# A change to a kernel

A Trainium2 kernel in Tile for eight cores. Each change is traced through the code before it is run; then its result is given, and at the end why.

## The inputs

From the reference program:

~~~python
kernel_name = 'mk_decoder_postln_d1_seqx_r4_b1d858'
~~~

The reference program's inputs, by name, type and shape, before any split over the cores:

~~~text
x: bfloat16 [4, 512, 512]
ctx_1024: bfloat16 [4, 512, 256]
L0_attn_W_in: bfloat16 [512, 2048]
L0_attn_conv_kernel: bfloat16 [1024, 1, 4]
L0_attn_conv_bias: bfloat16 [1024]
L0_attn_W_x: bfloat16 [1024, 160]
L0_attn_W_dt: bfloat16 [128, 1024]
L0_attn_b_dt: bfloat16 [1024]
L0_attn_W_out: bfloat16 [1024, 512]
L0_attn_A_log: bfloat16 [1024, 16]
L0_attn_D: bfloat16 [1024]
L0_xattn_Wq: bfloat16 [128, 256]
L0_xattn_bq: bfloat16 [128]
L0_xattn_Wk: bfloat16 [128, 256]
L0_xattn_bk: bfloat16 [128]
L0_ffn_weight: bfloat16 [512, 512]
L0_ffn_bias: bfloat16 [512]
~~~

## The kernel

This version passes the check below. Parts that the changes do not touch are left out, as marked.

~~~python
import numpy as np
from concourse import mybir
import concourse.bass as bass
from concourse.replica_groups import CoreAddress, logical_to_physical_core_id, get_dma_mask_from_physical
A = mybir.AluOpType
F = mybir.ActivationFunctionType
AX = mybir.AxisListType
POOL = mybir.EngineType.Pool
BF = mybir.dt.bfloat16
F32 = mybir.dt.float32
F16 = mybir.dt.float16
MAGIC = 12582912.0
# ... lines 13 to 31 left out
    to = logical_to_physical_core_id(base + target_rank, arm.node_id_4)
# ... lines 33 to 48 left out
class Plan:
    HOP = 0.15
    PEN = {"V": 8.0, "G": 2.0}
    def __init__(self, caps):
        self.ops, self.wr, self.rd, self.caps = [], {}, {}, caps
    def add(self, eng, cost, fn, r=(), w=(), due=0.0, lat=0.0, at=0.0, after=()):
        o = Op()
        o.engs = eng if isinstance(eng, dict) else {eng: cost}
        o.fn, o.due, o.lat, o.at = fn, due, lat, at
        o.bufs = [b for b in {id(b): b for b in (*r, *w) if isinstance(b, Buf)}.values()]
        deps = {id(d): d for d in after}
        for t in r:
            k = id(t) if isinstance(t, Buf) else t
            if k in self.wr:
                deps[id(self.wr[k])] = self.wr[k]
            self.rd.setdefault(k, []).append(o)
        for t in w:
            k = id(t) if isinstance(t, Buf) else t
            for d in self.rd.get(k, []) + ([self.wr[k]] if k in self.wr else []):
                if d is not o:
                    deps[id(d)] = d
            self.wr[k], self.rd[k] = o, []
        o.deps = list(deps.values())
        for b in o.bufs:
            b.users += 1
        o.end = None
        self.ops.append(o)
        return o
    def run(self):
# ... lines 78 to 82 left out
        while pend:
# ... lines 84 to 90 left out
            while progress:
                progress = False
                for e in free:
# ... lines 94 to 119 left out
                    o.end = o.fin + o.lat
# ... lines 121 to 132 left out
            if not cand:
                raise RuntimeError("plan is stuck %r" % [(o.fn.__code__.co_firstlineno, o.due, [b.tag for b in o.bufs if not b.held], [d.fn.__code__.co_firstlineno for d in o.deps if d.end is None]) for o in pend[:40]])
            now = min(cand)
        for o in order:
# ... lines 137 to 139 left out
            o.fn(o.eng)
        return order
def kernel(tc, ins, outs):
    nc = tc.nc
    V, S, G, T, SP = nc.vector, nc.scalar, nc.gpsimd, nc.tensor, nc.sync
    x, ctx = ins["x"], ins["ctx_1024"]
    NJ = 4
    ET = mybir.EngineType
    EN = {"V": V, "G": G}
    with tc.sbuf_pool(name="cst", bufs=1) as cp, tc.sbuf_pool(name="wrk", bufs=2) as wp, \
            tc.psum_pool(name="ps", bufs=1) as pp, tc.tile_pool(name="dr", bufs=1, space=bass.MemoryType.DRAM) as dp, \
            tc.manual_schedule(engines={ET.PE, ET.DVE, ET.Activation, ET.Pool}):
        caps = dict(d1=3, gen=2, yp=1, op=1, E=4, b=3, t1=2, so=3, qe=2, qo=2, p_=2, yz=2, mt=2, wf=1, pe=1, pn=1,
                    wT=1, wqz=1, atT=1, fA=1, fC=1, bA=1, bB=2, zs=2, zq=1, o3=1)
        P = Plan(caps)
        def PS(tag, shape=(128, 512), dt=F32):
            return Buf(tag, lambda: pp.tile(list(shape), dt, name=tag, tag=tag, bufs=caps[tag]))
        def SB(tag, shape, dt=BF):
            return Buf(tag, lambda: wp.tile(list(shape), dt, name=tag, tag=tag, bufs=caps[tag]))
        x_rows = cp.tile([128, 4, 512], BF, name="x_rows", tag="sxr")
        w_ih = cp.tile([128, 4, 512], BF, name="w_ih", tag="swin")
# ... lines 161 to 167 stand in the diff
        ck = cp.tile([128, 4, 4], BF, name="ck")
# ... lines 169 to 174 stand in the diff
        SP.dma_start(out=w_dt[:], in_=ins["L0_attn_W_dt"][:, :])
        bdt = cp.tile([1, 512], BF, name="bdt")
        SP.dma_start(out=bdt[:], in_=ins["L0_attn_b_dt"].rearrange("(o e) -> o e", o=1))
        alog = cp.tile([128, 4, 16], BF, name="alog")
        SP.dma_start(out=alog[:], in_=ins["L0_attn_A_log"].rearrange("(p j) n -> p j n", j=4))
        SP.dma_start(out=x_rows[:, 2:4, :], in_=X[:, 2:4, :])
        SP.dma_start(out=w_ig[:], in_=W[:, :, 1, bass.ds(half * 512, 512)])
        dvec = cp.tile([128, 4], BF, name="dvec")
        SP.dma_start(out=dvec[:], in_=ins["L0_attn_D"].rearrange("(p j) -> p j", j=4))
        w_out = cp.tile([128, 4, 512], BF, name="w_out")
        SP.dma_start(out=w_out[:], in_=ins["L0_attn_W_out"].rearrange("(p j) h -> p j h", j=4))
        fw = cp.tile([128, 4, 512], BF, name="fw")
        c_sb = cp.tile([128, 4, 256], BF, name="c_sb")
# ... lines 188 to 190 left out
        def late_loads(e):
            SP.dma_start(out=c_sb[:], in_=ctx[0].rearrange("(a p) c -> p a c", p=128))
            SP.dma_start(out=wq[:, 0, :], in_=ins["L0_xattn_Wq"][:, :])
            SP.dma_start(out=wq[:, 1, :], in_=ins["L0_xattn_Wk"][:, :])
            SP.dma_start(out=bqk[:, 0:1], in_=ins["L0_xattn_bq"].rearrange("(p o) -> p o", o=1))
            SP.dma_start(out=bqk[:, 1:2], in_=ins["L0_xattn_bk"].rearrange("(p o) -> p o", o=1))
            SP.dma_start(out=fw[:], in_=ins["L0_ffn_weight"].rearrange("(a p) d -> p a d", p=128))
            SP.dma_start(out=fb[:], in_=ins["L0_ffn_bias"][:].partition_broadcast(128))
        for t, tm in dict(x0=3.0, w_ih=5.3, ck=3.4, cb=3.4, w_x=6.0, w_dt=6.5, alog=6.7, x1=7.5, w_ig=9.0, w_out=10.5).items():
            P.add("DMA_" + t, 0.01, lambda e: None, w=[t], at=tm)
        idn = cp.tile([128, 128], BF, name="idn")
        G.memset(idn[:], 0.0)
        G.affine_select(out=idn[:], in_=idn[:], compare_op=A.not_equal, fill=1.0, base=0,
                        pattern=[[-1, 128]], channel_multiplier=1)
        idh = cp.tile([128, 128], BF, name="idh")
        G.tensor_scalar(idh[:], idn[:], 0.5, 0.0, A.mult, A.add)
        idf = cp.tile([128, 128], F16, name="idf")
        G.tensor_scalar(idf[:], idn[:], 1.0, 0.0, A.mult, A.add)
        onb = cp.tile([128, 128], BF, name="onb")
        V.memset(onb[:], 1.0)
        junk_w = cp.tile([128, 128], BF, name="junk_w")
        V.memset(junk_w[:], 0.0)
        eps = cp.tile([128, 1], F32, name="eps")
        V.memset(eps[:], EPS)
        ones = cp.tile([1, 256], BF, name="ones")
        V.memset(ones[:], 1.0)
        hid = cp.tile([128, 4, 516], BF, name="hid", tag="shid")
        V.memset(hid[:, :, 0:3], 0.0)
# ... lines 219 to 223 left out
        S.preload_act_table_set("silu_and_others")
        hA = S.partition_id() % 2
        gat = [nc.dram_tensor("gat0", [128, 8, 512], BF), cp.tile([128, 8, 512], BF, name="gat1")]
        pdt = [cp.tile([128, 256], BF, name=f"pdt{t}") for t in range(2)]
        rdt = [cp.tile([128, 256], BF, name=f"rdt{t}") for t in range(2)]
        pbc = [cp.tile([32, 256], BF, name=f"pbc{t}") for t in range(2)]
# ... lines 230 to 233 left out
        rcv = [t[:] for t in rdt + rbc + ryo + gat]
        xT = [cp.tile([128, 2, 2, 256], BF, name=f"xT{t}") for t in range(2)]
        diag = cp.tile([128, 4, 5, 128], BF, name="diag")
        cbf = cp.tile([128, 4], F32, name="cbf")
        hs = [cp.tile([128, 4, 2, 128], BF, name=f"hs{t}") for t in range(2)]
        Wh = w_ih[:].rearrange("p k (e j) -> p k j e", j=4)
# ... lines 240 to 247 left out
        Be = [cp.tile([128, 16, 128], BF, name=f"Be{t}") for t in range(2)]
        Cb = [cp.tile([128, 2, 16, 128], BF, name=f"Cb{t}") for t in range(2)]
        dB = [[cp.tile([128, 4, 128], BF, name=f"dB{t}_{q}") for q in range(4)] for t in range(2)]
        wu = [cp.tile([128, 4, 128], BF, name=f"wu{t}") for t in range(2)]
        bcs = [cp.tile([32, 256], BF, name=f"bcs{t}") for t in range(2)]
        bc_d = [dp.tile([2, 16, 128], BF, name=f"bc_d{t}") for t in range(2)]
        bb_d = [dp.tile([16, 128], BF, name=f"bb_d{t}") for t in range(2)]
        bcT = [cp.tile([128, 64], F32, name=f"bcT{t}") for t in range(2)]
        gT = [cp.tile([128, 128], BF, name=f"gT{t}") for t in range(2)]
        gb = [cp.tile([128, 128], BF, name=f"gb{t}") for t in range(2)]
        carry = [cp.tile([128, 16], BF, name=f"carry{j}") for j in range(NJ)]
        tmp0 = [cp.tile([128, 16], BF, name=f"tmp{j}") for j in range(NJ)]
        wT = Buf("wT", lambda: cp.tile([128, 4, 512], BF, name="wT", tag="sxr"))
        wqz = Buf("wqz", lambda: cp.tile([128, 4, 512], BF, name="wqz", tag="swin"))
        ctxT = [cp.tile([128, 512], BF, name=f"ctxT{c}") for c in range(2)]
        wqT = [cp.tile([128, 2, 128], BF, name=f"wqT{c}") for c in range(2)]
# ... lines 264 to 270 stand in the diff
                    pt = PS("gen", (128, 1024), BF)
                    def tr(e, kk=kk, pt=pt):
                        ptv = pt[:, 0:512].rearrange("p (k c) -> p k c", k=2)
                        for k in range(2):
                            for a in range(2):
                                T.transpose(ptv[:, k, a * 128:a * 128 + 128],
                                            x_rows[:, th * 2 + a, (kk * 2 + k) * 128:(kk * 2 + k) * 128 + 128], idn[:])
                    def ev(e, kk=kk, pt=pt):
                        ptv = pt[:, 0:512].rearrange("p (k c) -> p k c", k=2)
                        if e == "V":
                            V.tensor_copy(xT[th][:, kk], ptv)
                        else:
                            S.activation(xT[th][:, kk], ptv, F.Copy)
# ... lines 284 to 295 stand in the diff
            def hidden(th, j, due):
                t0 = th * 256
                hp = PS("d1" if not th else "gen")
# ... lines 299 to 305 stand in the diff
                def mm(e):
                    for k in range(4):
                        T.matmul(dst()[:, off:off + 256], diag[:, j, k, :], hid[:, j, t0 + k:t0 + k + 256], start=(k == 0), stop=(k == 3))
                return mm
            def silu(th, j, src, off):
                return lambda e: S.activation(hs[th][:, j].rearrange("p a k -> p k a"),
                                              src()[:, off:off + 256].rearrange("p (k a) -> p k a", a=2), F.Silu, bias=cbf[:, j:j + 1])
            def send_x(th, due):
                def fn(e):
                    for arm in tc.SwitchCoreId([POOL], n=128):
                        kw, m = route(arm, (arm.logical % 8) ^ 1)
# ... lines 317 to 354 stand in the diff
                        T.transpose(tp[:, a * 32:a * 32 + 32], bcs[th][:, a * 128:a * 128 + 128], idn[0:32, 0:32])
                P.add("PE", 0.15, tr, r=[f"bcs{th}"], w=[tp], due=due + 0.2)
                P.add("V", 0.13, lambda e: V.tensor_copy(bcT[th][:], tp[:, 0:64]), r=[tp], w=[f"bcT{th}"], due=due + 0.3)
                for q in range(4):
                    def mk(e, q=q):
                        EN[e].tensor_tensor(dB[th][q][:], idn[:].unsqueeze(1).to_broadcast([128, 4, 128]),
                                            bcT[th][:, 32 + q * 4:36 + q * 4].unsqueeze(2).to_broadcast([128, 4, 128]), A.mult)
                    P.add({"V": 0.6, "G": 0.99} if not th else {"G": 0.99, "V": 0.6}, 0, mk, r=[f"bcT{th}"], w=[f"dB{th}{q}"], due=due + 1 + q * 2)
                pr = cp.tile([128, 16], F32, name=f"pr{th}")
                gs = cp.tile([128, 1], F32, name=f"gs{th}")
                def gm(e):
                    V.tensor_tensor(pr[:], bcT[th][:, 0:16], bcT[th][:, 16:32], A.mult)
                    V.tensor_reduce(gs[:], pr[:], AX.X, A.add)
                    V.tensor_scalar(gT[th][:], idn[:], gs[:, 0:1], None, A.mult)
                P.add("V", 0.6, gm, r=[f"bcT{th}"], w=[f"gT{th}"], due=due + 7)
                gp = PS("gen")
                P.add("PE", 0.11, lambda e: T.matmul(gp[:, 0:128], onb[:], gT[th][:], start=True, stop=True), r=[f"gT{th}"], w=[gp], due=due + 7.5)
                P.add("V", 0.2, lambda e: V.tensor_copy(gb[th][:], gp[:, 0:128]), r=[gp], w=[f"gb{th}"], due=due + 8)
                P.add({"G": 1.11, "V": 0.34}, 0,
                      lambda e: EN[e].tensor_tensor(wu[th][:], u[th][:, :, 0, :], gb[th][:].unsqueeze(1).to_broadcast([128, 4, 128]), A.mult),
                      r=[f"gb{th}"] + [f"u{th}{j}" for j in range(NJ)], w=[f"wu{th}"], due=due + 9)
            def softplus(th, j0, n, due):
# ... lines 377 to 390 stand in the diff
                    S.activation(mt[:, 0:c], mt[:, 0:c], F.Exp, scale=-1.0)
                    S.activation(mt[:, 0:c], mt[:, 0:c], F.Ln, bias=1.0)
                P.add("A", 0.6 + 0.65 * n, ae, r=[dps, "lnexp"], w=[mt], due=due + 0.5)
                dc = dcat[th]
                def fin(e):
                    V.scalar_tensor_tensor(dc[:, js, 0:2, :], dps[:, 0:c].rearrange("p (j a k) -> p j a k", a=2, k=128), 0.0,
                                           mt[:, 0:c].rearrange("p (j a k) -> p j a k", a=2, k=128), A.max, A.add)
                P.add("V", 0.07 + 0.27 * n, fin, r=[dps, mt], w=[f"de{th}{j}" for j in range(j0, j0 + n)], due=due + 1)
                def fin2(e):
                    E_ = EN[e]
                    E_.tensor_tensor(dc[:, js, 2, :], dc[:, js, 0, :], dc[:, js, 1, :], A.add)
# ... lines 402 to 414 stand in the diff
                def tr(e):
                    for jj in range(n):
                        T.transpose(tp[:, jj * 128:jj * 128 + 128], u[th][:, j0 + jj, 1, :], idn[:])
# ... lines 418 to 430 stand in the diff
                hidden(1, j, 13.0 + j)
                P.add("PE", 0.5, conv(1, j, 0, (lambda j=j: cv1.t[:, j // 2, :]), (j % 2) * 256), r=[f"diag{j}", f"hid{j}0", f"hid{j}1"] + ([cv1] if j else []),
                      w=[cv1], due=13.5 + j)
            E, B_, SO, DS, Q, Y, Z, OP = {}, {}, {}, {}, {}, {}, {}, {}
            ex_last = {}
            E2P = (5, 7, 9, 11, 13)
            def thj(g):
                return g // 8, g // 2 % 4, g % 2
            def unit_a(g, after=()):
                th, j, h = thj(g)
                hs_ = slice(h * 8, h * 8 + 8)
                d = D(g)
                E[g] = SB("E", (128, 3, 8, 128))
                e2 = g in E2P
                for n in range(8):
                    o = P.add("A", 0.374 if e2 else 0.507, lambda e, n=n: S.activation(
                        E[g][:, 0:2, n, :] if e2 else E[g][:, :, n, :], dcat[th][:, j, 0:2] if e2 else dcat[th][:, j], F.Exp,
                        scale=aneg[:, j, h * 8 + n:h * 8 + n + 1]),
                              r=[f"d{th}{j}", f"de{th}{j}", "aneg", "lnexp"] + ([E[g]] if n else []), w=[E[g]] if n == 0 else [], due=d + n * 0.1, after=after)
                    ex_last.setdefault(g, []).append(o)
                if e2:
                    def ep(e):
                        G.tensor_tensor(E[g][:, 2, :, 1:128], E[g][:, 0, :, 1:128], E[g][:, 1, :, 1:128], A.mult)
                        G.memset(E[g][:, 2, :, 0:1], 0.0)
                    P.add("G", 2.2, ep, r=[E[g]], w=[f"E2{g}"], due=d + 3.5, after=ex_last[g])
# ... lines 456 to 462 stand in the diff
                    P.add("V", 0.09, lambda e: V.tensor_tensor(tmp0[j][:], a20[:, j, :], carry[j][:], A.mult),
                          r=["a20", f"carry{j}0", f"carry{j}1"], w=[f"tmp{j}"], due=d + 3)
                SO[g] = SB("so", (128, 8, 128))
                DS[g] = [PS("d1") for _ in range(2)]
                for q in range(2):
                    cs = slice(h * 8 + q * 4, h * 8 + q * 4 + 4)
                    P.add("PE", 0.43, lambda e, q=q, cs=cs: T.matmul(DS[g][q][:], uT[th][:, j, :], dB[th][h * 2 + q][:], start=True, stop=False),
                          r=[f"uT{th}{j}", f"dB{th}{h * 2 + q}"], w=[DS[g][q]], due=d + 3.5)
                for q in range(2):
                    cs = slice(h * 8 + q * 4, h * 8 + q * 4 + 4)
                    def dm(e, q=q, cs=cs):
                        if th:
                            T.matmul(DS[g][q][:].rearrange("p (n k) -> p n k", k=128)[:, :, 0], idn[:], tmp0[j][:, cs], start=False, stop=False)
                        T.matmul(DS[g][q][:], idn[:], t1[:, q * 4:q * 4 + 4], start=False, stop=True)
                    P.add("PE", 0.45, dm, r=[t1, DS[g][q]] + ([f"tmp{j}"] if th else []), w=[DS[g][q]], due=d + 4.1)
                    def sc(e, q=q):
                        V.tensor_tensor_scan(SO[g][:, q * 4:q * 4 + 4].rearrange("p n k -> p (n k)"),
                                             E[g][:, 2, q * 4:q * 4 + 4].rearrange("p n k -> p (n k)"), DS[g][q][:], 0.0, A.mult, A.add)
                    P.add("V", 1.12, sc, r=[DS[g][q], E[g]] + ([f"E2{g}"] if e2 else []) + ([SO[g]] if q else []), w=[SO[g]], due=d + 4.5)
            def unit_b(g):
                th, j, h = thj(g)
                hs_ = slice(h * 8, h * 8 + 8)
                d = D(g)
                Q[g] = [SB("qe", (128, 8, 128)), SB("qo", (128, 8, 128))]
                P.add({"G": 2.07, "V": 0.6}, 0, lambda e: EN[e].tensor_tensor(Q[g][1][:], SO[g][:], Cb[th][:, 1, hs_], A.mult),
                      r=[SO[g], f"Cb{th}"], w=[Q[g][1]], due=d + 7.0)
                p_ = SB("p_", (128, 8, 128))
                def pf(e):
                    if th:
                        V.tensor_tensor(p_[:, :, 0], E[g][:, 0, :, 0], carry[j][:, hs_], A.mult)
# ... lines 493 to 495 left out
                    V.tensor_tensor(p_[:, :, 1:128], E[g][:, 0, :, 1:128], SO[g][:, :, 0:127], A.mult)
                P.add("V", 0.7, pf, r=[SO[g], E[g]] + ([f"carry{j}{h}"] if th else []), w=[p_] + ([] if th else [f"carry{j}{h}"]), due=d + 7.0)
                P.add("V", 0.6, lambda e: V.tensor_tensor(Q[g][0][:], p_[:], Cb[th][:, 0, hs_], A.mult), r=[p_, f"Cb{th}"], w=[Q[g][0]], due=d + 7.5)
                i = g // 2
                if h == 0:
                    Y[i] = PS("yp")
                y = Y[i]
                def ym(e):
                    if h == 0:
                        T.matmul(y[:, 0:256], diag[:, j, 4, :], hsf(th, j), start=True, stop=False)
                        T.matmul(y[:, 0:128], idn[:], wu[th][:, j, :], start=False, stop=False)
                    for a in range(2):
                        for n in range(8):
                            T.matmul(y[:, a * 128:a * 128 + 128], idn[:], Q[g][a][:, n], start=False, stop=(h == 1 and n == 7 and a == 1))
                P.add("PE", 1.4, ym, r=[Q[g][0], Q[g][1], f"diagD{j}", f"hs{th}{j}", f"wu{th}"] + ([y] if h else []), w=[y], due=d + 9.0)
                if h:
                    Z[i] = SB("yz", (128, 256))
                    P.add("V", 0.34, lambda e: V.tensor_tensor(Z[i][:], y[:, 0:256], Gt[:, j, th].rearrange("p a k -> p (a k)"), A.mult),
                          r=[y, f"Gt{j}"], w=[Z[i]], due=d + 10.0)
                    if j == 0:
                        OP[th] = PS("op", (128, 4, 2, 128))
                        def xi_(e):
                            for b in range(2):
                                T.matmul(OP[th][:, 2 * b:2 * b + 2], idh[:], xT[th][:, b].rearrange("p k (t a) -> p k a t", a=2), start=True, stop=False)
                        P.add("PE", 0.8, xi_, r=[Z[i], f"xT{th}0", f"xT{th}1"], w=[OP[th]], due=d + 10.0)
                    def om(e):
                        for hb in range(4):
                            T.matmul(OP[th][:, hb].rearrange("p a k -> p (a k)"), w_out[:, j, hb * 128:hb * 128 + 128], Z[i][:],
                                     start=False, stop=(j == NJ - 1 and hb % 2 == 1))
                    P.add("PE", 0.8, om, r=[Z[i], "w_out", OP[th]], w=[OP[th]], due=d + 10.5)
            for g in range(3):
                unit_a(g)
            bd = D(3) - 0.5
            o_sl = P.add("A", 1.28, lambda e: S.preload_act_table_set("silu_and_others"), r=["lnexp"], w=["silu2"], due=bd,
                         after=ex_last[0] + ex_last[1] + ex_last[2] + [o for o in P.ops if "A" in o.engs])
            silus = []
            for j in range(NJ):
                gp = PS("gen")
                def gm(e, j=j, gp=gp):
                    for t in range(2):
                        for k in range(4):
                            T.matmul(gp[:, t * 256:t * 256 + 256], Wg[:, k, j, :], xT[t][:, k // 2, k % 2], start=(k == 0), stop=(k == 3))
                P.add("PE", 1.2, gm, r=["w_ig", "xT00", "xT01", "xT10", "xT11"], w=[gp], due=(bd - 4 if j < 2 else bd + 1), after=() if j < 2 else [o_sl])
                def gs_(e, j=j, gp=gp):
                    S.activation(Gt[:, j].rearrange("p f a k -> p f k a"), gp[:, 0:512].rearrange("p (f k a) -> p f k a", f=2, a=2), F.Silu)
                silus.append(P.add("A", 0.48, gs_, r=[gp, "silu2"], w=[f"Gt{j}"], due=bd + 0.1 + (0 if j < 2 else 1)))
            for j in range(NJ):
                silus.append(P.add("A", 0.36, silu(1, j, (lambda j=j: cv1.t[:, j // 2, :]), (j % 2) * 256), r=[cv1, "cbf", "silu2"], w=[f"hs1{j}"], due=bd + 0.5))
            o_l2 = P.add("A", 1.28, lambda e: S.preload_act_table_set("natural_log_exp_and_others"), w=["lnexp"], due=bd + 2, after=silus)
            xw = PS("gen")
            def wx1(e):
                for j in range(NJ):
                    T.matmul(xw[0:32, 256:512], w_x[:, j, 128:160], hsf(1, j), start=(j == 0), stop=(j == NJ - 1))
                for j in range(NJ):
                    T.matmul(xw[:, 0:256], w_x[:, j, 0:128], hsf(1, j), start=(j == 0), stop=(j == NJ - 1))
            P.add("PE", 1.4, wx1, r=[f"hs1{j}" for j in range(NJ)] + ["w_x"], w=[xw], due=bd + 4)
            def ev1(e):
                V.tensor_copy(pbc[1][:], xw[0:32, 256:512])
                V.tensor_copy(pdt[1][:], xw[:, 0:256])
            P.add("V", 0.66, ev1, r=[xw], w=["pbc1", "pdt1"], due=bd + 4.5)
            send_x(1, bd + 5)
            P.add("SP", 0.1, late_loads, w=["late"], due=14.0, at=14.0, lat=9.0)
            softplus(1, 0, 2, bd + 8)
            softplus(1, 2, 2, bd + 14)
            bc_ops(1, bd + 7)
            P.add("A", 0.15, lambda e: S.activation(a20[:], d20[:], F.Exp), r=["d200", "d202", "lnexp"], w=["a20"], due=bd + 17)
# ... lines 562 to 570 left out
            for a in range(4):
                P.add("V", 0.6, lambda e, a=a: V.tensor_reduce(wmx[:, a:a + 1], fw[:, a, :], AX.X, A.max, apply_absolute_value=True),
                      r=["late"], w=[f"wmx{a}"], due=S0 + a)
            def wsf(e):
                V.tensor_scalar(wsc[:], wmx[:], 1e-8, 1.0 / 127.0, A.max, A.mult)
                V.reciprocal(winv[:], wsc[:])
            P.add("V", 0.25, wsf, r=[f"wmx{a}" for a in range(4)], w=["wsc"], due=S0 + 5)
            for a in range(4):
                wf = SB("wf", (128, 512), F32)
                P.add({"G": 0.74, "V": 0.33}, 0, lambda e, a=a, wf=wf: EN[e].tensor_scalar(wf[:], fw[:, a, :], winv[:, a:a + 1], mag[:, 0:1], A.mult, A.add),
                      r=["wsc"], w=[wf], due=S0 + 8 + a * 6)
                P.add({"G": 0.66, "V": 0.33}, 0, lambda e, a=a, wf=wf: EN[e].tensor_scalar(wqz[:, a, :], wf[:], -MAGIC, wsc[:, a:a + 1], A.add, A.mult),
                      r=[wf, "wsc"] + [f"hid{j}1" for j in range(NJ)] + ([wqz] if a else []), w=[f"wqz{a}"] + ([] if a else [wqz]), due=S0 + 9 + a * 6)
                tp = PS("gen", (128, 1024), BF)
                def tr(e, a=a, tp=tp):
                    for kd in range(4):
                        T.transpose(tp[:, kd * 128:kd * 128 + 128], wqz[:, a, kd * 128:kd * 128 + 128], idn[:])
                P.add("PE", 0.43, tr, r=[f"wqz{a}", wqz], w=[tp], due=S0 + 10 + a * 6)
                P.add("A", 0.48, lambda e, a=a, tp=tp: S.activation(wT[:, :, a * 128:a * 128 + 128], tp[:, 0:512].rearrange("p (k o) -> p k o", k=4), F.Copy),
                      r=[tp, "xT00", "xT01", "xT10", "xT11"] + ([wT] if a else []), w=[f"wT{a}"] + ([] if a else [wT]), due=S0 + 11 + a * 6)
            bqf = cp.tile([128, 2], F32, name="bqf")
            P.add("V", 0.07, lambda e: V.tensor_copy(bqf[:], bqk[:]), r=["late"], w=["bqf"], due=S0)
            for c in range(2):
                tp = PS("gen", (128, 1024), BF)
                def tr(e, c=c, tp=tp):
                    for a in range(4):
                        T.transpose(tp[:, a * 128:a * 128 + 128], c_sb[:, a, c * 128:c * 128 + 128], idn[:])
                    for w in range(2):
                        T.transpose(tp[:, 512 + w * 128:640 + w * 128], wq[:, w, c * 128:c * 128 + 128], idn[:])
                P.add("PE", 0.65, tr, r=["late"], w=[tp], due=S0 + c * 3)
                P.add("A", 0.48, lambda e, c=c, tp=tp: S.activation(ctxT[c][:], tp[:, 0:512], F.Copy), r=[tp], w=[f"ctxT{c}"], due=S0 + 1 + c * 3)
                P.add("V", 0.2, lambda e, c=c, tp=tp: V.tensor_copy(wqT[c][:], tp[:, 512:768].rearrange("p (w d) -> p w d", w=2)),
                      r=[tp], w=[f"wqT{c}"], due=S0 + 1 + c * 3)
            for w in range(2):
                qp = PS("gen")
                def mm(e, w=w, qp=qp):
                    for c in range(2):
                        T.matmul(qp[:], wqT[c][:, w, :], ctxT[c][:], start=(c == 0), stop=(c == 1))
                P.add("PE", 0.86, mm, r=["ctxT0", "ctxT1", "wqT0", "wqT1"], w=[qp], due=S0 + 8 + w * 3)
                P.add("A", 0.57, lambda e, w=w, qp=qp: S.activation(qk[w][:], qp[:], F.Identity, bias=bqf[:, w:w + 1]),
                      r=[qp, "bqf"], w=[f"qk{w}"], due=S0 + 9 + w * 3)
            rsum = cp.tile([128, 4, 4], F32, name="rsum")
            rmean = cp.tile([128, 4], F32, name="rmean")
            for m in range(4):
                ad = S0 + 15 + m * 7
                ep = PS("gen")
# ... lines 617 to 620 left out
                P.add("PE", 1.7, lambda e, m=m, ep=ep: T.matmul(ep[:], qk[0][:, m * 128:m * 128 + 128], qk[1][:], start=True, stop=True),
                      r=["qk0", "qk1"], w=[ep], due=ad)
                P.add("V", 0.6, lambda e, ep=ep, nm=nm: V.tensor_reduce(nm[:], ep[:], AX.X, A.max, negate=True), r=[ep], w=[f"nm{m}"], due=ad + 1)
                P.add("A", 0.66, lambda e, ep=ep, nm=nm, sm=sm, pe=pe: S.activation(pe[:], ep[:], F.Exp, bias=nm[:, 0:1], accum_out=sm[:, 0:1]),
                      r=[ep, f"nm{m}", "lnexp"], w=[pe], due=ad + 2)
                P.add("V", 0.1, lambda e, rs=rs, sm=sm: V.reciprocal(rs[:], sm[:]), r=[pe], w=[f"rs{m}"], due=ad + 2.5)
                P.add({"G": 0.74, "V": 0.26}, 0, lambda e, rs=rs, pe=pe, pn=pn: EN[e].tensor_scalar(pn[:], pe[:], rs[:, 0:1], 1.0, A.mult, A.mult),
                      r=[pe, f"rs{m}"], w=[pn], due=ad + 3)
                rp = PS("gen")
                def rsm_(e, pn=pn, rp=rp):
                    for a in range(4):
                        T.matmul(rp[:, a:a + 1], pn[:, a * 128:a * 128 + 128], onb[:, 0:1], start=True, stop=True)
                P.add("PE", 0.25, rsm_, r=[pn], w=[rp], due=ad + 3.5)
                P.add("V", 0.07, lambda e, m=m, rp=rp: V.tensor_copy(rsum[:, m, :], rp[:, 0:4]), r=[rp], w=[f"rsum{m}"], due=ad + 4)
                tp = PS("gen", (128, 1024), BF)
                def tr(e, pn=pn, tp=tp):
                    for a in range(4):
                        T.transpose(tp[:, a * 128:a * 128 + 128], pn[:, a * 128:a * 128 + 128], idn[:])
                P.add("PE", 0.43, tr, r=[pn], w=[tp], due=ad + 4)
                P.add("A", 0.48, lambda e, m=m, tp=tp: S.activation(atT[:, :, m * 128:m * 128 + 128], tp[:, 0:512].rearrange("p (a m) -> p a m", a=4), F.Copy),
                      r=[tp] + [f"Gt{j}" for j in range(NJ)] + ([atT] if m else []), w=[f"atT{m}"] + ([] if m else [atT]), due=ad + 5)
            def center(e):
                V.tensor_reduce(rmean[:], rsum[:].rearrange("p m a -> p a m"), AX.X, A.add)
                V.tensor_scalar(rmean[:], rmean[:], -1.0 / 512, -1.0 / 512, A.mult, A.add)
            P.add("V", 0.3, center, r=[f"rsum{m}" for m in range(4)], w=["rmean"], due=S0 + 42)
            for a in range(4):
                P.add({"G": 0.74, "V": 0.22}, 0, lambda e, a=a: EN[e].tensor_scalar(atT[:, a, :], atT[:, a, :], rmean[:, a:a + 1], 1.0, A.add, A.mult),
                      r=["rmean", atT] + [f"atT{m}" for m in range(4)], w=[f"atc{a}"], due=S0 + 43 + a)
            def tail(th, due):
# ... lines 650 to 657 left out
                def part(dst, sel, hs2, tok, eng):
                    def f(e):
                        d_ = dst[:, hs2]
                        if eng == "A":
                            S.activation(d_, op[:, hs2, bass.ds(1 - hA if sel else hA, 1), :].rearrange("p h o k -> p h (o k)"), F.Copy)
# ... lines 663 to 675 left out
                P.add("G", 0.5, snd, r=[t + "py0", t + "py1"], w=[t + "ryo"], due=nx(), lat=1.6)
                r2 = PS("gen")
                def rm(src, first):
                    def f(e):
                        for k in range(4):
                            T.matmul(r2[:], src[:, k, :], atT[:, k, :], start=(first and k == 0), stop=False)
                        for k in range(4):
                            T.matmul(r2[:, k * 128:k * 128 + 128], src[:, k, :], idn[:], start=False, stop=(not first and k == 3))
                    return f
                ac = [f"atc{a}" for a in range(4)]
                P.add("PE", 1.7, rm(own[th], True), r=[t + "ow0", t + "ow1", atT] + ac, w=[r2], due=nx())
                P.add("PE", 1.7, rm(ryo[th], False), r=[t + "ryo", r2, atT] + ac, w=[r2], due=nx())
                zs, zq = SB("zs", (128, 4, 128)), SB("zq", (128, 4, 128))
                P.add({"V": 0.33, "G": 1.1}, 0, lambda e: EN[e].tensor_tensor(zs[:], own[th][:], ryo[th][:], A.add),
                      r=[t + "ow0", t + "ow1", t + "ryo"], w=[zs], due=nx(0))
                P.add("A", 0.53, lambda e: S.activation(zq[:], zs[:], F.Square), r=[zs], w=[zq], due=nx(0))
                def sm_(e):
                    for i, src in enumerate((zs, zq)):
                        for k in range(4):
                            T.matmul(op[:, 0, 0, i:i + 1], src[:, k, :], onb[:, 0:1], start=(k == 0), stop=(k == 3))
                P.add("PE", 0.5, sm_, r=[zs, zq, op], w=[op], due=nx(0))
                msq, ms, v1 = small("msq"), small("ms"), small("v1")
                def e1(e):
                    S.activation(msq[:], op[:, 0, 0, 0:1], F.Square, scale=1.0 / 512)
                    S.activation(ms[:], op[:, 0, 0, 1:2], F.Copy, scale=1.0 / 512)
# ... lines 701 to 706 left out
                P.add("A", 0.66, lambda e: S.activation(sq[:].rearrange("p k t -> p (k t)"), r2[:], F.Square, scale=512.0 ** -0.5, accum_out=var2[:, 0:1]),
                      r=[r2], w=[sq, t + "var2"], due=nx())
                def f2(e):
                    S.activation(r_[:], v1[:], F.Ln, scale=EPS, bias=var2[:, 0:1])
                    S.activation(sg[:], r_[:], F.Exp, scale=0.5)
                    S.activation(r_[:], r_[:], F.Exp, scale=-0.5)
                P.add("A", 0.6, f2, r=[t + "v1", t + "var2"], w=[t + "sg"], due=nx(0))
                am, s0, xi, xs = small("am"), small("s0"), small("xi"), small("xs")
                def f3(e):
                    V.tensor_reduce(am[:], r2[:], AX.X, A.max, apply_absolute_value=True)
                    V.tensor_scalar(am[:], am[:], 1.0 / 127.0, None, A.mult)
                P.add("V", 0.8, f3, r=[r2], w=[t + "am"], due=nx(0))
                def f4(e):
                    V.scalar_tensor_tensor(s0[:], sg[:], 1e-12, am[:], A.mult, A.max)
# ... lines 721 to 723 left out
                P.add("V", 0.73, lambda e: V.tensor_scalar(xh[:], r2[:], xi[:, 0:1], HALF_MAGIC, A.mult, A.add), r=[r2, t + "xi"], w=[xh], due=nx())
# ... lines 725 to 735 left out
                P.add("V", 0.33, lambda e: V.tensor_scalar(xqT[1][:], tp2[:, 256:512], -HALF_MAGIC, None, A.add), r=[tp2], w=[xqT[1]], due=nx(0))
# ... lines 737 to 742 left out
                P.add("V", 0.66, lambda e: V.scalar_tensor_tensor(r3[:], y3[:], xs[:, 0:1], xb[:], A.mult, A.add), r=[y3, xb], w=[r3], due=nx())
# ... lines 744 to 753 left out
                P.add("V", 0.46, lambda e: V.tensor_scalar(o3[:], r3[:], mv[:, 0:1], rstd[:, 0:1], A.subtract, A.mult),
                      r=[r3, t + "rstd"], w=[o3], due=nx())
# ... lines 756 to 774 left out
~~~

## The check

Each version is built for the chip and then run in the instruction-level simulator with its race detector on. The run must end, and the outputs must be finite and agree with the reference within bounds. A version can fail by a data race, a semaphore race, a deadlock, NaN or inf, wrong values, a read of memory that it has not written, or a refusal by the build. The simulator fills memory that was never written with NaN and refuses most reads of bytes that still belong to an earlier tile. Tile gives a tile its slot at its first write; tiles of one tag take their slots in the order in which the code first writes them, while other ready work may be reordered; a deadlock over slots is found when the kernel is built. The race detector takes semaphore waits and drains, with what follows from them, as order. Queue order serves between TensorE's matmuls and transposes, except in the row-tile case below; on another engine it does not order a compute instruction's write after an earlier compute instruction's read, whatever the distance. It also counts as data races, when nothing orders them, two engines on one PSUM bank and 32-partition quadrant, reads included; two matmuls from different row tiles of one tiling mode into one bank and quadrant; and two Pool instructions in which different Q7 cores both read or both write the same 16 partitions, the cores being counted from each operand's start partition. A wait on an engine's compute instruction covers its earlier compute instructions. Most reads of SBUF or PSUM bytes last written under another tensor's name are refused, padding included.

## Change 1, to the kernel above

~~~diff
--- before.py
+++ after.py
@@ -161,7 +161,6 @@
         w_ig = cp.tile([128, 4, 512], BF, name="w_ig", tag="sig")
         X = x[0].rearrange("(a p) h -> p a h", p=128)
         W = ins["L0_attn_W_in"].rearrange("(k p) (g e) -> p k g e", p=128, g=2)
-        S.dma_start(out=x_rows[:, 0:2, :], in_=X[:, 0:2, :])
         pid = SP.partition_id()
         half = pid % 2
         SP.dma_start(out=w_ih[:], in_=W[:, :, 0, bass.ds(half * 512, 512)])
@@ -169,6 +168,7 @@
         S.dma_start(out=ck[:], in_=ins["L0_attn_conv_kernel"].rearrange("(p j) o k -> p j (o k)", j=4))
         cb = cp.tile([128, 4], BF, name="cb")
         S.dma_start(out=cb[:], in_=ins["L0_attn_conv_bias"].rearrange("(p j) -> p j", j=4))
+        S.dma_start(out=x_rows[:, 0:2, :], in_=X[:, 0:2, :])
         w_x = cp.tile([128, 4, 160], BF, name="w_x")
         S.dma_start(out=w_x[:], in_=ins["L0_attn_W_x"].rearrange("(p j) d -> p j d", j=4))
         w_dt = cp.tile([128, 512], BF, name="w_dt")
@@ -264,7 +264,7 @@
         qk = [cp.tile([128, 512], F32, name=f"qk{w}", tag=f"qk{w}") for w in range(2)]
         with tc.collective(replica_groups=[list(range(8))], shared_outs=rcv, sems=6) as cc:
             jw = pp.tile([128, 512], F32, name="gen", tag="gen", bufs=caps["gen"])
-            for _ in range(18):
+            for _ in range(22):
                 T.matmul(jw[:, 0:128], onb[:], junk_w[:], start=True, stop=True)
             def x_transposes(th):
                 for kk in range(2):
@@ -284,12 +284,17 @@
                     P.add("PE", 0.43, tr, r=[f"x{th}"], w=[pt], due=th * 9.0)
                     P.add("V" if kk else "A", 0.33 if kk else 0.48, ev, r=[pt], w=[f"xT{th}{kk}"], due=th * 9.0 + 0.5)
             x_transposes(0)
+            def warm(e):
+                for _ in range(14):
+                    T.matmul(jw[:, 0:128], onb[:], junk_w[:], start=True, stop=True)
+            jw = PS("yp")
+            P.add("PE", 0.8, warm, r=["xT00", "xT01"], w=[jw], due=0.6)
             P.add("V", 0.07, lambda e: V.tensor_copy(cbf[:], cb[:]), r=["cb"], w=["cbf"], due=1.0)
             for j in range(NJ):
                 def dg(e, j=j):
                     for k in range(4):
-                        V.tensor_scalar(diag[:, j, k, :], idn[:], ck[:, j, k:k + 1], None, A.mult)
-                P.add("V", 0.65, dg, r=["ck"], w=[f"diag{j}"], due=1.0 + j * 1.5)
+                        EN[e].tensor_scalar(diag[:, j, k, :], idn[:], ck[:, j, k:k + 1], None, A.mult)
+                P.add("V" if j < 3 else "G", 0.65 if j < 3 else 2.3, dg, r=["ck"], w=[f"diag{j}"], due=0.1 + j * 0.8)
                 def dd(e, j=j):
                     G.tensor_scalar(diag[:, j, 4, :], idn[:], dvec[:, j:j + 1], None, A.mult)
                 P.add("G", 0.6, dd, r=["w_out"], w=[f"diagD{j}"], due=20.0 + j)
@@ -299,7 +304,7 @@
                 def mm(e):
                     for k in range(4):
                         T.matmul(hp[:, 0:256], Wh[:, k, j, :], xT[th][:, k // 2, k % 2], start=(k == 0), stop=(k == 3))
-                P.add("PE", 0.5, mm, r=["w_ih", f"xT{th}0", f"xT{th}1"], w=[hp], due=due)
+                P.add("PE", 0.45, mm, r=["w_ih", f"xT{th}0", f"xT{th}1"], w=[hp], due=due)
                 P.add("V", 0.33, lambda e: V.tensor_copy(hid[:, j, 3 + t0:259 + t0], hp[:, 0:256]), r=[hp], w=[f"hid{j}{th}"], due=due + 0.5)
             def conv(th, j, due, dst, off):
                 t0 = th * 256
@@ -317,38 +322,56 @@
                         cc.remote_dma(rbc[th][:], pbc[th][:], remote_sem=cc.sems[th], dma_engine_mask=low(m, 2), **kw)
                         cc.remote_dma(rdt[th][:], pdt[th][:], remote_sem=cc.sems[th], dma_engine_mask=low(m, 8), **kw)
                     cc.wait_inc(cc.sems[th], 10, acquire=[rdt[th][:], rbc[th][:]])
-                P.add("G", 0.5, fn, r=[f"pbc{th}", f"pdt{th}"], w=[f"rx{th}"], due=due, lat=1.7)
+                P.add("G", 0.5, fn, r=[f"pbc{th}", f"pdt{th}"], w=[f"rx{th}"], due=due, lat=2.4)
             def hsf(th, j):
                 return hs[th][:, j].rearrange("p a k -> p (a k)")
             dt_ps, bc_ps = PS("yp"), PS("gen")
             for j in range(NJ):
                 hidden(0, j, 1.0 + j)
                 vp = PS("d1")
-                P.add("PE", 0.5, conv(0, j, 0, (lambda vp=vp: vp.t), 0), r=[f"diag{j}", f"hid{j}0"], w=[vp], due=1.5 + j)
-                P.add("A", 0.36, silu(0, j, (lambda vp=vp: vp.t), 0), r=[vp, "cbf"], w=[f"hs0{j}"], due=2.0 + j)
+                P.add("PE", 0.45, conv(0, j, 0, (lambda vp=vp: vp.t), 0), r=[f"diag{j}", f"hid{j}0"], w=[vp], due=2.2 + j)
+                P.add("A", 0.36, silu(0, j, (lambda vp=vp: vp.t), 0), r=[vp, "cbf"], w=[f"hs0{j}"], due=2.7 + j)
                 def wx(e, j=j):
+                    T.matmul(dt_ps[:, 0:256], w_x[:, j, 0:128], hsf(0, j), start=(j == 0), stop=(j == NJ - 1))
                     T.matmul(bc_ps[0:32, 0:256], w_x[:, j, 128:160], hsf(0, j), start=(j == 0), stop=(j == NJ - 1))
-                    T.matmul(dt_ps[:, 0:256], w_x[:, j, 0:128], hsf(0, j), start=(j == 0), stop=(j == NJ - 1))
-                P.add("PE", 0.3, wx, r=[f"hs0{j}", "w_x"] + ([bc_ps, dt_ps] if j else []), w=[bc_ps, dt_ps], due=2.5 + j)
+                P.add("PE", 0.25, wx, r=[f"hs0{j}", "w_x"] + ([bc_ps, dt_ps] if j else []), w=[bc_ps, dt_ps], due=3.4 + j)
             P.add("A", 0.26, lambda e: S.activation(pbc[0][:], bc_ps[0:32, 0:256], F.Copy), r=[bc_ps], w=["pbc0"], due=7.0)
             P.add("V", 0.33, lambda e: V.tensor_copy(pdt[0][:], dt_ps[:, 0:256]), r=[dt_ps], w=["pdt0"], due=7.0)
             send_x(0, 7.0)
             o_ld = P.add("A", 1.28, lambda e: S.preload_act_table_set("natural_log_exp_and_others"),
-                         r=[f"hs0{j}" for j in range(NJ)], w=["lnexp"], due=8.0)
+                         r=[f"hs0{j}" for j in range(NJ)] + ["pbc0"], w=["lnexp"], due=8.0)
             P.add("A", 0.2, lambda e: S.activation(aneg[:], alog[:], F.Exp), r=["alog", "lnexp"], w=["aneg_e"], due=8.0)
             P.add("V", 0.1, lambda e: V.tensor_scalar(aneg[:], aneg[:], -1.0, None, A.mult), r=["aneg_e"], w=["aneg"], due=8.0)
             def bc_ops(th, due):
                 P.add("V", 0.2, lambda e: V.tensor_tensor(bcs[th][:], pbc[th][:], rbc[th][:], A.add),
                       r=[f"rx{th}", f"pbc{th}"], w=[f"bcs{th}"], due=due)
                 def dma(e):
-                    SP.dma_start(out=bb_d[th][:, :], in_=bcs[th][0:16, 0:128])
+                    if th:
+                        SP.dma_start(out=bb_d[th][:, :], in_=bcs[th][0:16, 0:128])
                     SP.dma_start(out=bc_d[th].rearrange("a n k -> n a k"), in_=bcs[th][16:32, :].rearrange("q (a k) -> q a k", a=2))
-                    SP.dma_start(out=Be[th][:].rearrange("p n k -> p (n k)"),
-                                 in_=bb_d[th].rearrange("n k -> (n k)").partition_broadcast(128))
-                    SP.dma_start(out=Cb[th][:].rearrange("p a n k -> p (a n k)"),
-                                 in_=bc_d[th].rearrange("a n k -> (a n k)").partition_broadcast(128))
-                P.add("SP", 0.3, dma, r=[f"bcs{th}"], w=[f"Be{th}"], due=due, lat=6.0)
-                P.add("SP", 0.3, lambda e: None, r=[f"Be{th}"], w=[f"Cb{th}"], due=due, lat=3.0)
+                    if th:
+                        SP.dma_start(out=Be[th][:].rearrange("p n k -> p (n k)"),
+                                     in_=bb_d[th].rearrange("n k -> (n k)").partition_broadcast(128))
+                    for a in (1, 0):
+                        SP.dma_start(out=Cb[th][:, a].rearrange("p n k -> p (n k)"),
+                                     in_=bc_d[th][a].rearrange("n k -> (n k)").partition_broadcast(128))
+                if th:
+                    P.add("SP", 0.3, dma, r=[f"bcs{th}"], w=[f"Be{th}"], due=due, lat=6.0)
+                    P.add("SP", 0.3, lambda e: None, r=[f"Be{th}"], w=[f"Cb{th}"], due=due, lat=3.0)
+                else:
+                    P.add("SP", 0.3, dma, r=[f"bcs{th}"], w=[f"Cb{th}"], due=due, lat=7.5)
+                    for q in range(4):
+                        qp = PS("d1" if q < 2 else "gen")
+                        def bm(e, q=q, qp=qp):
+                            for n in range(4):
+                                T.matmul(qp[:, n * 128:n * 128 + 128], idn[0:32, q * 4 + n:q * 4 + n + 1].to_broadcast([32, 128]), bcs[th][:, 0:128],
+                                         start=True, stop=True)
+                        P.add("PE", 0.26, bm, r=[f"bcs{th}"], w=[qp], due=due + 0.3 + (q // 2) * 5)
+                        dst = Be[th][:, q * 4:q * 4 + 4].rearrange("p n k -> p (n k)")
+                        P.add({"V": 0.6} if q < 2 else {"A": 0.6}, 0, lambda e, qp=qp, dst=dst: S.activation(dst, qp[:], F.Copy) if e == "A" else V.tensor_copy(dst, qp[:]),
+                              r=[qp], w=[f"Beq{q}"], due=due + 0.6 + (q // 2) * 5)
+                    for h in range(2):
+                        P.add("X", 0.01, lambda e: None, r=[f"Beq{2 * h}", f"Beq{2 * h + 1}"], w=[f"Be0{h}"], due=due)
                 tp = PS("gen", (128, 1024), BF)
                 def tr(e):
                     for a in range(2):
@@ -377,14 +400,23 @@
                 dps = PS("d1" if not th else "gen")
                 js = slice(j0, j0 + n)
                 c = n * 256
+                if n == 1:
+                    wj1 = w_dt[:].rearrange("p (e j) -> p j e", j=4)[:, j0, :]
+                    def ma(e):
+                        T.matmul(dps[:, 0:256], bdt[:].rearrange("o (e j) -> o j e", j=4)[:, j0, :], ones[:], start=True, stop=False)
+                        T.matmul(dps[:, 0:256], wj1, pdt[th][:], start=False, stop=False)
+                    P.add("PE", 0.25, ma, r=["w_dt", f"pdt{th}"], w=[dps], due=due - 1)
                 def mm(e):
+                    if n == 1:
+                        T.matmul(dps[:, 0:256], wj1, rdt[th][:], start=False, stop=True)
+                        return
                     for jj in range(n):
                         o = dps[:, jj * 256:jj * 256 + 256]
                         wj = w_dt[:].rearrange("p (e j) -> p j e", j=4)[:, j0 + jj, :]
                         T.matmul(o, bdt[:].rearrange("o (e j) -> o j e", j=4)[:, j0 + jj, :], ones[:], start=True, stop=False)
                         T.matmul(o, wj, pdt[th][:], start=False, stop=False)
                         T.matmul(o, wj, rdt[th][:], start=False, stop=True)
-                P.add("PE", 0.65 * n, mm, r=["w_dt", f"pdt{th}", f"rx{th}"], w=[dps], due=due)
+                P.add("PE", 0.4 * n if n > 1 else 0.13, mm, r=["w_dt", f"pdt{th}", f"rx{th}"] + ([dps] if n == 1 else []), w=[dps], due=due)
                 mt = SB("mt", (128, 512), F32)
                 def ae(e):
                     S.activation(mt[:, 0:c], dps[:, 0:c], F.Abs)
@@ -402,13 +434,13 @@
                     if th:
                         E_.tensor_tensor(d20[:, js, :], aneg[:, js, :], dc[:, js, 2, 0:1].to_broadcast([128, n, 16]), A.mult)
                     E_.memset(dc[:, js, 2, 0:1], BIG)
-                P.add({"V": 0.2 + 0.13 * n, "G": 0.4 + 0.3 * n} if not th else {"G": 0.4 + 0.3 * n, "V": 0.2 + 0.13 * n}, 0, fin2,
+                P.add({"V": 0.2 + 0.13 * n} if not th and j0 == 0 else {"V": 0.2 + 0.13 * n, "G": 0.4 + 0.3 * n} if not th else {"G": 0.4 + 0.3 * n, "V": 0.2 + 0.13 * n}, 0, fin2,
                       r=[f"de{th}{j}" for j in range(j0, j0 + n)] + (["aneg"] if th else []),
                       w=[f"d{th}{j}" for j in range(j0, j0 + n)] + ([f"d20{j0}"] if th else []), due=due + 1.2)
                 def fin3(e):
                     EN[e].tensor_tensor(u[th][:, js].rearrange("p j a k -> p j (a k)"), dc[:, js, 0:2, :].rearrange("p j a k -> p j (a k)"),
                                         hs[th][:, js].rearrange("p j a k -> p j (a k)"), A.mult)
-                P.add({"V": 0.07 + 0.27 * n, "G": 0.56 * n} if not th else {"G": 0.56 * n, "V": 0.07 + 0.27 * n}, 0, fin3,
+                P.add({"V": 0.07 + 0.27 * n} if not th and j0 == 0 else {"V": 0.07 + 0.27 * n, "G": 0.56 * n} if not th else {"G": 0.56 * n, "V": 0.07 + 0.27 * n}, 0, fin3,
                       r=[f"de{th}{j}" for j in range(j0, j0 + n)] + [f"hs{th}{j}" for j in range(j0, j0 + n)],
                       w=[f"u{th}{j}" for j in range(j0, j0 + n)], due=due + 1.3)
                 tp = PS("gen", (128, 1024), BF)
@@ -418,13 +450,13 @@
                 P.add("PE", 0.11 * n, tr, r=[f"u{th}{j}" for j in range(j0, j0 + n)], w=[tp], due=due + 1.7)
                 P.add("V", 0.06 + 0.07 * n, lambda e: V.tensor_copy(uT[th][:, js, :], tp[:, 0:n * 128].rearrange("p (j e) -> p j e", e=128)),
                       r=[tp], w=[f"uT{th}{j}" for j in range(j0, j0 + n)], due=due + 2)
-            T0, ST = 16.0, 4.6
+            T0, ST = 13.5, 4.6
             def D(g):
                 return T0 + ST * g
-            softplus(0, 0, 1, 8.5)
-            softplus(0, 1, 2, D(0) + 4.0)
-            softplus(0, 3, 1, D(0) + 8.0)
-            bc_ops(0, 9.0)
+            softplus(0, 0, 1, 8.0)
+            softplus(0, 1, 1, D(0) + 4.0)
+            softplus(0, 2, 2, D(0) + 8.0)
+            bc_ops(0, 10.0)
             x_transposes(1)
             cv1 = PS("op", (128, 2, 512))
             for j in range(NJ):
@@ -456,7 +488,7 @@
                 B_[g] = SB("b", (128, 8, 128))
                 P.add({"V": 0.6, "G": 2.07} if g == 0 else {"G": 2.07, "V": 0.6}, 0,
                       lambda e: EN[e].tensor_tensor(B_[g][:], Be[th][:, hs_], u[th][:, j, 0, :].unsqueeze(1).to_broadcast([128, 8, 128]), A.mult),
-                      r=[f"Be{th}", f"u{th}{j}"], w=[B_[g]], due=d + 1.0)
+                      r=[f"Be{th}" if th else f"Be0{h}", f"u{th}{j}"], w=[B_[g]], due=d + 1.0)
                 t1 = SB("t1", (128, 8, 128))
                 P.add("V", 0.6, lambda e: V.tensor_tensor(t1[:], E[g][:, 1], B_[g][:], A.mult), r=[E[g], B_[g]], w=[t1], due=d + 4.0, after=ex_last[g])
                 if th and h == 0:
~~~

### Trace

1. The diff, hunk by hunk.
- Load of `x_rows[:, 0:2, :]` moves behind `ck` and `cb` on the ScalarE queue.
- Start-up matmuls on `jw` (tag gen) go from 18 to 22.
- A new `warm` op; `jw` is rebound to `PS("yp")`; `dg` for j=3 goes to Pool; dues change.
- `hidden` has a lower cost; `send_x` has lat 2.4; `wx` swaps its two matmuls; `o_ld` also reads `pbc0`.
- `bc_ops(0)` makes `Be[0]` with PE broadcasts (two `qp` in d1, two in gen) instead of through `bb_d[0]`; `Cb` is loaded in two DMAs; a planner engine "X" appears.
- `softplus` with n=1 is split into `ma` and `mm`; `fin2`/`fin3` for th=0, j0=0 are V only.
- T0 becomes 13.5; the th=0 splits become (0,1), (1,1), (2,2).
- `unit_a` reads `Be0{h}` when th=0.

2. Load order. Does anything read `x_rows` before the moved load? The first reader is `tr` in `x_transposes(0)`, emitted by the plan after both loads of `x_rows`. The moved line still precedes it in the code, so Tile records a read after a write. The tag sxr is still first written by `x_rows`, then by `wT`. The other half still comes from `SP.dma_start(out=x_rows[:, 2:4, :]...`. No consumer loses its producer.

3. `jw` rebinding. The 22 matmuls run at once on the old gen tile. `warm` looks `jw` up when the plan emits it, so it writes the new Buf: 14 matmuls of [128,128], `start=True`, from `onb` and `junk_w`, both memset earlier. Can it strand tag yp, with cap 1? The Buf has one user. `dt_ps` is first written by `wx`, which needs `hs00`, hence conv, hence `hidden`, hence `xT00` and `xT01`. `warm` needs only these two, and has due 0.6 against 3.4. It holds nothing others must free, so yp passes from `jw` to `dt_ps`. Both are written by TensorE, with one row tile of 128 rows, where queue order serves.

4. Diagonal on Pool. `P.add("V" if j < 3 else "G", ...)` gives `e` "V" or "G", both keys of `EN`. For j=3 Pool writes `diag[:, 3, 0..3, :]` from SBUF `idn` and scalar `ck[:, 3, k:k+1]`; no operand is PSUM. All operands start at partition 0 and cover 128, so core k keeps its own 16 partitions. `dd` writes slot 4, other bytes. Legal and disjoint.

5. `wx`. For j=0..3, `dt_ps` and `bc_ps` lie in different banks (yp, gen), each with `start` at j=0 and `stop` at j=3. Swapping them changes neither bank's sequence. `o_ld` waiting for `pbc0` adds a dependency on an A op that needs only `bc_ps`; no cycle arises.

6. PE broadcast values. `lhsT = idn[0:32, i:i+1].to_broadcast([32, 128])` with i = q*4+n, and `rhs = bcs[0][:, 0:128]`, K=32. Out[m,k] = sum over p of idn[p,i]*bcs[p,k] = bcs[i,k]. At q=0, n=0 this is row 0; at q=1, n=2 row 6; at q=3, n=3 row 15. The old path copied `bcs[0:16, 0:128]` to all partitions, so `Be[m,i,k] = bcs[i,k]`: the same. The values are bf16, multiplied by 1 and 0 into fp32, so the copy back to bf16 is exact.

7. Legality of that matmul. Column step 0 is inside the fast weight load range of -1,023 to 1,024 elements that the Trainium skill's TensorE page gives. The output is 128 fp32 columns at n*128, up to 512: one bank. Four `start=True` matmuls share the bank; does a later one spoil an earlier one? The PSUM page says `first_mm` clears bits, not data, over the bank, and each group is one matmul, so nothing is left to accumulate. All four start at row 0, so there is one row tile. `idn` rows 0 to 31 and all 32 rows of `bcs` are written (`tensor_tensor` over `bcs[th][:]`).

8. Who writes all of `Be[0]`? `dst = Be[th][:, q*4:q*4+4]` covers 0:4, 4:8, 8:12, 12:16. q<2 is V, q>=2 is A; `dst` and `qp` are default arguments, so the late-binding trap is avoided. Is a view of a tile before its first write accepted? `rcv = [t[:] for t in rdt + ...]` does that with tiles written only later. `unit_a(0)` reads 0:8 after `Be00` (Beq0, Beq1); `unit_a(1)` reads 8:16 after `Be01`. No printed reader of `Be[0]` uses the old token, and Tile tracks the bytes besides. `F.Copy` is filler in every table set, so the set in force does not matter.

9. DMA. For th=0 `bb_d[0]` is neither written nor read; the guards `if th` remove both sides. `bc_d[0]` is written whole, then read as `bc_d[th][a]` for a=1, 0 into `Cb[:, 1]`, `Cb[:, 0]`, together all of `Cb`. Tile orders the DRAM write before the reads.

10. Split softplus. For j0=0, `ma` issues the bias matmul with `start=True`, then `pdt` with no flags; `mm` adds `rdt` with `stop=True` into `dps[:, 0:256]`. `mm` reads and writes `dps`, so it follows `ma`, and `ae` follows `mm`. No other Buf shares the bank while held, so no `start` clears its bits. `rdt` is read only after `rx0`. j=0, 1, 2-3 cover all four. For n=2 (c=512) the loop finishes each 256-column group before the next. `mt` is [128,512], enough.

11. d1 slots (3). Early `ma` for j0=0 and j0=1 can hold two. Can `bm` q0/q1 then starve? Each `dps` is freed by `mm`, `ae`, `fin`, none of which needs d1. The dangerous holders are the two banks of `DS[0]`, whose `dm` waits on t1, B_, `Be00`. They need `dB`, which needs `tp`, `bcT` and V work after `bcs0`, with a due of 17.0; `bm` needs only `bcs0`, due 10.3. Dues put `bm` first.

12. gen slots (2). Gate `gp` for j=0, 1 waits for `o_sl`, whose `after` lists every earlier A op, now including the A copies of `bm` q2 and q3, which need gen. If both gates took gen before those, the plan would be stuck. Gates have due 26.8-4 = 22.8; q2 and q3 have 15.3 and are ready once `bcs0` exists. Before that, `x_transposes(1)`, four `hidden(1)` and four convs (dues 9 to 16.5) stand ahead of the gates on PE, and gates need `w_ig` at 9.0. Whether an idle PE may take a far-due op lies in lines 94 to 119, left out. The printed dues favour the working order; it stays a risk.

13. Engine "X". The plan's table of engines is in lines left out; names such as `"DMA_" + t` are already accepted, so the table seems not to be a fixed list of real engines. The op emits nothing.

14. PSUM collisions. Each `qp` is a whole bank; V or A reads it after `bm`'s last matmul, and the next tenant waits for the release. The banks total 3+2+1+2 = 8, unchanged.

15. Weighing. No printed line yields wrong values, unwritten bytes or an unordered access. The riskiest new access is the read of `Be[0]` by `unit_a`, closed by `r=[f"Be{th}" if th else f"Be0{h}", ...]` and the four `dst` quarters. The remaining doubt is a stuck plan over gen, possible but not shown. The forecast is a pass.

Verdict before the run: it passes the check (chance of passing: 80 in 100).

### Result

The version passed the check.

## Why change 1 passed

A near version read memory that it had not written, or went out of bounds:

~~~text
concourse.bass_interp.WorkerFailure: Worker process crashed during simulation: 1 (exit code 1), 4 (exit code 1), 5 (exit code 1), 6 (exit code 1), 7 (exit code 1), 8 (exit code 1)
Worker 1 raised RuntimeError: Attempt to read data for sbuf tensor u0_192 (id: 59) accessed memory that's partially uninitialized
(The other workers' errors are in this exception's `raised`, and on stderr.)
~~~

From that version to this one:

~~~diff
--- before.py
+++ after.py
@@ -455,7 +455,7 @@
                 return T0 + ST * g
             softplus(0, 0, 1, 8.0)
-            bc_ops(0, 10.0)
             softplus(0, 1, 1, D(0) + 4.0)
             softplus(0, 2, 2, D(0) + 8.0)
+            bc_ops(0, 10.0)
             x_transposes(1)
             cv1 = PS("op", (128, 2, 512))
~~~

The place most easily broken is the order of the calls that build the plan. `Plan.add` gives a reader a dependency on a token's writer only `if k in self.wr`, so a read of a token whose writer has not yet been added gets no dependency and raises no error. In `bc_ops`, the `wu` op reads `u[th][:, :, 0, :]`, all four j, under `[f"u{th}{j}" for j in range(NJ)]`. Those tokens are written by `fin3` in `softplus`.

Here `softplus(0, 0, 1, 8.0)`, `softplus(0, 1, 1, ...)` and `softplus(0, 2, 2, ...)` add u00, then u01, then u02 and u03, all before `bc_ops(0, 10.0)`. The `wu` op therefore waits for all four.

The near version calls `bc_ops` after the first softplus. Only u00 is then known; the other three reads get no dependency, and their later writers instead wait for `wu` as an earlier reader. The message, "sbuf tensor u0_192 ... partially uninitialized", fits: one quarter written, three not. It names no instruction, but the diff moves only the call of `bc_ops(0)`, and `wu` is the only op in `bc_ops` that reads `u[0]`. Tile cannot help, since the read is emitted before the writes. The rule comes from the code of `Plan.add`; the refusal of unwritten bytes comes from the message.

On a chip. No chip run of this version is shown, and a pass in the simulator leaves that open.

The trace in hindsight. The forecast rested on a sweep that missed the decisive check: step 10 established that j=0, 1 and 2-3 "cover all four", but no step asked whether those writers are added before `wu` in `bc_ops(0)` reads their tokens. The `Be[0]` read named riskiest is sound: all four `Beq` writers are added before `unit_a`.

Step 12 rested on left-out lines 94 to 119, and step 13 guessed at the planner's engine table. The pass settles both for this build: the plan did not get stuck, and "X" was accepted. It also settles the d1 doubt of step 11.

To carry over. When a change splits or reorders the calls that register ops in a planner that skips tokens without a writer, check for each reader that every writer whose value it needs is added before it.
